# A change to a kernel

A Trainium2 kernel in raw Bass. Each change is traced through the code before it is run; then its result is given, and at the end why.

## The inputs

From the reference program:

~~~python
kernel_name = 'mk_gnn_resnorm_d2_gnn_r64_b9f274'
~~~

The reference program's inputs, by name, type and shape:

~~~text
x: float32 [100000, 128]
src: int32 [25000]
dst: int32 [25000]
edge_attr_3: float32 [25000, 3]
L0_gnn_W1: float32 [128, 131]
L0_gnn_b1: float32 [128]
L0_gnn_W2: float32 [128, 256]
L1_gnn_Wq: float32 [3, 128, 128]
L1_gnn_bq: float32 [3, 128]
L1_gnn_Wk: float32 [3, 128, 128]
L1_gnn_bk: float32 [3, 128]
L1_gnn_Wv: float32 [3, 128, 128]
L1_gnn_bv: float32 [3, 128]
L1_gnn_Ws: float32 [3, 128, 128]
L1_gnn_bs: float32 [3, 128]
~~~

## The kernel

This version passes the check below. Parts that the changes do not touch are left out, as marked.

~~~python
import numpy as np
import concourse.bass as bass
from concourse import mybir
from concourse.alu_op_type import AluOpType as ALU
from contextlib import ExitStack
FP32 = mybir.dt.float32
BF16 = mybir.dt.bfloat16
I32 = mybir.dt.int32
U8 = mybir.dt.uint8
ACT = mybir.ActivationFunctionType
N_NODES, N_EDGES, D = 100000, 25000, 128
P = 128
J = 4
T = P * J
NT = -(-N_EDGES // T)
# ... lines 16 to 18 left out
LAYERS = 3
DENSE_TILES = -(-N_NODES // T)
UNROLL = 4
# ... lines 22 to 27 stand in the diff
def gnn_program(nc, x, xsrc_idx, xdst_idx, slot_ids, dst_pad, wT, w1a, w1b, w2a, w2b,
                wqT, wkT, bq, wv, bv, ws, bs, bs_col, out):
    ctx = ExitStack()
    with ctx:
        def sb(name, shape, dt=FP32):
            return ctx.enter_context(nc.sbuf_tensor(name, shape, dt))
        def pb(name, shape=(P, 512), dt=FP32):
            return ctx.enter_context(nc.psum_tensor(name, list(shape), dt))
        def sem(name):
            return ctx.enter_context(nc.semaphore(name))
# ... lines 38 to 44 left out
        scat_d = nc.dram_tensor("scat_d", (NT, P, J), I32).ap()
        ord_d = nc.dram_tensor("ord_d", (1, NS), U8).ap()
        ident = sb("ident", [P, P])
        one = sb("one", [1, P])
        w1a_s, w2a_s, w2b_s = sb("w1a_s", [P, D]), sb("w2a_s", [P, D]), sb("w2b_s", [P, D])
# ... lines 50 to 59 stand in the diff
        endcol = sb("endcol", [P, NC])
# ... lines 61 to 71 left out
        xr = sb("xr", [P, 4, J, D])
        xT = sb("xT", [P, 2, T])
        yb = sb("yb", [P, J, D])
        x1 = sb("x1", [P, 4, J, D])
# ... lines 76 to 93 stand in the diff
        g2T = sb("g2T", [P, 2, T])
        rr = sb("rr", [P, 4, J, D])
        r1, r2 = rr[:, 0:2], rr[:, 2:4]
        mrow = sb("mrow", [P, 2, J, D])
        sel = sb("sel", [P, 2, J, P])
# ... lines 99 to 105 left out
        wqT_s, wkT_s = sb("wqT_s", [P, LAYERS, D]), sb("wkT_s", [P, LAYERS, D + 1])
        bq_s = sb("bq_s", [P, LAYERS])
        minus = sb("minus", [P, 800])
        lg = sb("lg", [P, 2, J])
# ... lines 110 to 125 stand in the diff
                step(i, i % UNROLL, lambda s, i=i: 0 <= i - s < NT)
            with eng.Fori(LO // UNROLL, HI // UNROLL) as r:
                for u in range(UNROLL):
                    step(r * UNROLL + u, u, lambda s: True)
            for i in range(HI, NT + SMAX):
                step(i, i % UNROLL, lambda s, i=i: 0 <= i - s < NT)
        def settle(eng):
            eng.sem_inc(s_passed, 1)
        def after(eng, chain, n):
            if not (isinstance(n, int) and n <= 0):
                eng.wait_ge(chain, n)
        def count(base, t, k=1):
            return t * k + (base + k)
        def slot_count(base, t, u, ring, by=16):
# ... lines 140 to 165 stand in the diff
                if on(4):
# ... lines 167 to 172 left out
            if on(1):
                t, k = i - 1, (u - 1) % 2
                pe.wait_ge(xT_r, count(b0, t))
# ... lines 176 to 191 stand in the diff
                    mm = nc.tensor.transpose(bank[2][:, j * P:(j + 1) * P], x1[:, k, j, :], ident[:, :])
                mm.then_inc(dC, 1)
            if on(3):
                t, k = i - 3, (u - 3) % 2
                pe.wait_ge(x1T_r, count(b0, t))
                pe.wait_ge(xT_r, count(b0, min(i, NT - 1) if isinstance(i, int) else i))
                if on(4) and not on(0):
                    pe.wait_ge(h1T_r, count(b0, t - 1))
                nc.tensor.matmul(bank[0][:, :], ws_s[:, 0, :], x1T[:, k, :], start=True, stop=True).then_inc(dD, 1)
# ... lines 201 to 220 stand in the diff
                t, k = i, u % 2
                act.wait_ge(dA, count(b0, t))
                if on(2):
                    act.wait_ge(dB, count(b0, t - 2))
# ... lines 225 to 237 left out
            if on(4):
                t, k = i - 4, (u - 4) % 2
                act.wait_ge(dE, count(b0, t))
# ... lines 241 to 305 stand in the diff
        m_out = [sem(f"m_out{k}") for k in range(4)]
        g_in = [sem(f"g_in{k}") for k in range(4)]
        f_in = [sem(f"f_in{k}") for k in range(2)]
# ... lines 309 to 311 left out
        s_e, s_a, s_v = ([sem(f"S_{w}{n}") for n in range(m)] for w, m in (("pe", 8), ("act", 7), ("dve", 1)))
# ... lines 313 to 315 left out
        t_out = [sem(f"t_out{k}") for k in range(2)]
        t_e, t_v = ([sem(f"T_{w}{n}") for n in range(3)] for w in ("pe", "dve"))
        t_a = sem("t_a")
        ai_in = [sem(f"ai_in{k}") for k in range(4)]
# ... lines 320 to 326 stand in the diff
        b_a = sem("b_a")
        bi_in = [sem(f"bi_in{k}") for k in range(4)]
        s_tail, s_row, s_crow, s_col, s_chain = (sem(n) for n in ("s_tail", "s_row", "s_crow", "s_col", "s_chain"))
        s_lt, s_exp, s_al, s_at, s_arg = (sem(n) for n in ("s_lt", "s_exp", "s_al", "s_at", "s_arg"))
        s_p0, s_p1, s_p2, s_ordout, s_ordin, s_scout = (sem(n) for n in ("s_p0", "s_p1", "s_p2", "s_ordout", "s_ordin", "s_scout"))
        s_prep, s_fixi, s_fixg, s_fixw, s_fd, s_fc, s_fo, s_wt = (sem(n) for n in (
            "s_prep", "s_fixi", "s_fixg", "s_fixw", "s_fd", "s_fc", "s_fo", "s_wt"))
# ... lines 334 to 340 stand in the diff
            for s, n in pairs:
# ... lines 342 to 348 stand in the diff
        def a_end(l):
            return ([(ah_out[k], in_slot(4, k, l + 1)) for k in range(4)]
                    + [(as_out[k], in_slot(2, k, l + 1)) for k in range(2)]
# ... lines 352 to 397 left out
        def over_chunks_pe(pe, q, kind, o):
# ... lines 399 to 410 left out
            for k in range(2):
                mm = nc.tensor.matmul(bank[7][0:HC, k:k + 1], crow[0:1, f + k * HC:f + (k + 1) * HC], one[0:1, 0:1],
                                      start=True, stop=True)
# ... lines 414 to 419 stand in the diff
                sp.dma_start(a[:, :], b).then_inc(s_w, 16)
            for a, b in ((ws_s, ws), (wv_s, wv), (wqT_s, wqT), (wkT_s, wkT)):
                sp.dma_start(a[:, :, :], b).then_inc(s_w, 16)
            sp.dma_start(bq_s[:, :], bq).then_inc(s_w, 16)
            sp.dma_start(bscol_s[:, :], bs_col).then_inc(s_w, 16)
            for a, shift in ((dp, 0), (di, 1), (dn, 2)):
# ... lines 426 to 437 stand in the diff
            sp.dma_start(bass.AP(ord_d.tensor, 0, [[P, HC], [HC * P, 2], [1, P]]), ordb[:, :, :]).then_inc(s_ordout, 16)
            sp.wait_ge(s_ordout, 16)
            sp.dma_start(ordrow[:, :], bass.AP(ord_d.tensor, 0, [[0, P], [1, NS]])).then_inc(s_ordin, 16)
# ... lines 441 to 492 left out
            def dst_step(i, u, on):
# ... lines 494 to 507 left out
                if on(1):
                    t, k = i - 1, (u - 1) % 2
                    k4 = (u - 1) % 4
                    sp.wait_ge(tg_in[k4], slot_count(0, t, k4, 4, 128))
# ... lines 512 to 520 stand in the diff
            pipeline(sp, dst_step)
# ... lines 522 to 533 left out
            for l in range(LAYERS):
                fix(l)
                def a_step(i, u, on, l=l):
# ... lines 537 to 550 left out
                    if on(1):
                        t, k = i - 1, (u - 1) % 4
                        sp.wait_ge(ag_in[k], slot_count(in_slot(4, k, l, 64), t, k, 4, 64))
                        settle(sp)
# ... lines 555 to 561 stand in the diff
                        node_store(sp, 3, i, u, on)
                pipeline(sp, a_step)
                wait_all(sp, a_end(l))
# ... lines 565 to 577 stand in the diff
                            sp.wait_ge(b_e[0], count(b0, t - 4))
                            if tail:
                                sp.wait_ge(b_v[2], (t - 4) * KT + (b0 + 2))
# ... lines 581 to 596 left out
        def _(gp):
# ... lines 598 to 630 left out
            def dst_step(i, u, on):
                if on(-1):
                    t, k = i + 1, (u + 1) % 4
                    k2 = (u + 1) % 2
# ... lines 635 to 649 left out
            for l in range(LAYERS):
# ... lines 651 to 654 left out
                def a_step(i, u, on, l=l):
                    if on(-1):
# ... lines 657 to 662 left out
                        for j in range(J):
                            gp.indirect_dma_start(er[:, k, j, 0:D], None, U[l],
                                                  bass.IndirectOffsetOnAxis(gi[:, k, j:j + 1], 0)).then_inc(ag_in[k], 16)
                pipeline(gp, a_step)
                wait_all(gp, a_end(l))
# ... lines 668 to 678 stand in the diff
                                              None, bounds_check=N_NODES - 1, oob_is_err=False).then_inc(s_fin[k2], 16)
            pipeline(gp, out_step)
            wait_all(gp, [(s_fin[k], in_slot(2, k, 1, 64)) for k in range(2)])
        @block.tensor
# ... lines 683 to 691 stand in the diff
                mm = nc.tensor.matmul(bank[6][0:1, n * HC:(n + 1) * HC], ccol[:, n:n + 1], ident[0:HC, 0:HC],
# ... lines 693 to 775 left out
            def dst_step(i, u, on):
# ... lines 777 to 785 left out
                if on(1):
                    t, k, k4 = i - 1, (u - 1) % 2, (u - 1) % 4
# ... lines 788 to 795 left out
                if on(2):
                    t, k = i - 2, u % 2
# ... lines 798 to 804 stand in the diff
                        mm = nc.tensor.matmul(bank[5][:, c], g1T[:, k, c], w2b_s[:, :], start=False, stop=True)
# ... lines 806 to 808 left out
            for l in range(LAYERS):
                b0 = l * NT
                def a_step(i, u, on, l=l, b0=b0):
                    if l == 0:
                        node_pe(pe, 3, i, u, on)
                    if on(1):
                        t, k, k4 = i - 1, (u - 1) % 2, (u - 1) % 4
# ... lines 816 to 823 left out
                    if on(2):
                        t, k = i - 2, u % 2
                        pe.wait_ge(a_a, count(b0, t))
# ... lines 827 to 841 stand in the diff
# ... lines 842 to 850 left out
                def b_step(i, u, on, l=l, b0=b0):
                    if on(1):
                        t, k, k4 = i - 1, (u - 1) % 2, (u - 1) % 4
# ... lines 854 to 873 left out
# ... lines 874 to 886 stand in the diff
                        act.wait_ge(s_e[2], count(0, i - 2))
                    nc.scalar.activation(eT[:, u % 2, :], bank[3][:, :], ACT.Copy).then_inc(s_a[0], 1)
                node_act(act, 1, i, u, on)
# ... lines 890 to 896 stand in the diff
                    if on(3):
                        act.wait_ge(S_out[0][k], slot_count(0, t - 2, k, 2))
                    nc.scalar.activation(mrow[:, k], chunk_rows(bank[4][:, :]), ACT.Relu).then_inc(s_a[1], 1)
# ... lines 900 to 921 left out
                if on(5):
                    t, k = i - 5, (u - 5) % 2
                    act.wait_ge(s_e[7], count(0, t))
                    if on(7):
                        act.wait_ge(S_out[3][k], slot_count(0, t - 2, k, 2))
                    nc.scalar.activation(r2[:, k], chunk_rows(bank[5][:, :]), ACT.Copy).then_inc(s_a[6], 1)
# ... lines 928 to 933 stand in the diff
                    if on(2):
                        act.wait_ge(t_e[2], count(0, i - 2))
                    nc.scalar.activation(eT[:, u % 2, :], bank[3][:, :], ACT.Copy).then_inc(t_a, 1)
# ... lines 937 to 957 stand in the diff
                nc.scalar.activation(va[:, :, :], va[:, :, :], ACT.Exp).then_inc(s_exp, 1)
                def b_step(i, u, on, l=l, b0=b0):
                    if on(2):
                        t, k = i - 2, u % 2
                        act.wait_ge(b_v[2], count(b0, t))
                        if on(4):
                            act.wait_ge(b_out[k], slot_count(in_slot(2, k, l), t - 2, k, 2))
                        nc.scalar.activation(e1[:, k], mrow[:, k], ACT.Relu).then_inc(b_a, 1)
                if l < LAYERS - 1:
# ... lines 967 to 985 stand in the diff
            link(nc.vector.tensor_scalar(notstart[:, :, :], va[:, :, :], -1.0, 1.0, ALU.mult, ALU.add))
            link(nc.vector.tensor_scalar(notlast[:, :, :], last[:, :, :], -1.0, 1.0, ALU.mult, ALU.add))
            link(nc.vector.tensor_scalar(nb[:, :, :], va[:, :, :], -BIG, None, ALU.mult))
# ... lines 989 to 995 left out
            link(nc.vector.reduce_max(ccol[:, 2:4], last[:, :, :], mybir.AxisListType.X))
            link(nc.vector.tensor_scalar(ccol[:, 2:4], ccol[:, 2:4], 0.0, None, ALU.is_equal))
            nc.vector.tensor_copy(va[:, :, :], last[:, :, :]).then_inc(s_p1, 1)
# ... lines 999 to 1010 stand in the diff
            nc.vector.tensor_copy(idx_all[:, :], bank[2][:, 0:NC]).then_inc(s_p2, 1)
            link(nc.vector.tensor_copy(nostart_row[:, :], bank[6][0:1, 0:NC]))
            link(nc.vector.tensor_copy(nolast_row[:, :], bank[6][0:1, NC:2 * NC]))
# ... lines 1014 to 1028 left out
            def src_step(i, u, on):
                node_dve1(dve, 1, i, u, on)
                if on(1):
# ... lines 1032 to 1048 stand in the diff
                if on(0):
# ... lines 1050 to 1053 left out
                if on(1):
# ... lines 1055 to 1060 left out
                    carry(dve, t, k, bank[4], t_v[1], t * 4)
                if on(2):
# ... lines 1063 to 1077 stand in the diff
            dve.wait_ge(s_fd, 16)
            nc.vector.tensor_scalar(alpha_c[:, :], slot_all[:, :], float(NS + 1), None, ALU.add).then_inc(s_fc, 1)
# ... lines 1080 to 1084 left out
            for l in range(LAYERS):
                b0 = l * NT
                def a_step(i, u, on, l=l, b0=b0):
# ... lines 1088 to 1093 left out
                    if on(2):
                        t, k = i - 2, u % 2
                        k4 = (u - 2) % 4
                        at = t * 5 + b0 * 5
# ... lines 1098 to 1100 left out
                        for j in range(J):
                            nc.vector.tensor_tensor_reduce(
                                out=junk[:, j, :], in0=bank[4 + j // 2][:, (j % 2) * (D + 1):(j % 2 + 1) * (D + 1)],
                                in1=er[:, k4, j, :], scale=float(D) ** -0.5, scalar=0.0, op0=ALU.mult, op1=ALU.add,
# ... lines 1105 to 1115 stand in the diff
                wait_all(dve, a_end(l))
# ... lines 1117 to 1132 left out
                def b_step(i, u, on, l=l, b0=b0):
                    tail = l == LAYERS - 1
# ... lines 1135 to 1146 left out
                    if on(2):
                        t, k, k4 = i - 2, u % 2, (u - 2) % 4
# ... lines 1149 to 1155 left out
                        else:
                            at = t * KT + b0
                            after(dve, b_v[2], at)
                            dve.wait_ge(rows_in[k4], slot_count(in_slot(4, k4, 2 + 3 * l), t, k4, 4, 48))
# ... lines 1160 to 1172 stand in the diff
    import numpy as _np
# ... lines 1174 to 1180 left out
    src, dst = get["src"], get["dst"]
# ... lines 1182 to 1213 left out
~~~

## The check

Each version is built for the chip and then run in the instruction-level simulator with its race detector on. The run must end, and the outputs must be finite and agree with the reference within bounds. A version can fail by a data race, a semaphore race, a deadlock, NaN or inf, wrong values, a read of memory that it has not written, or a refusal by the build. The simulator fills memory that was never written with NaN and refuses most reads of bytes that still belong to an earlier tile.

## Change 1, to the kernel above

~~~diff
--- before.py
+++ after.py
@@ -22,6 +22,10 @@
 SMIN, SMAX = -2, 8
 LO = SMAX
 HI = LO + UNROLL * ((NT + SMIN - LO) // UNROLL)
+SPLIT = 96
+SKIP_AT = LAYERS * (D + 1)
+LAST_AT = SKIP_AT + LAYERS * D
+NBIAS = LAST_AT + D
 BIG = 1.0e30
 EPS = 1e-5
 SKIP = 1.0e6
@@ -50,10 +54,9 @@
         w1b_s = sb("w1b_s", [4, D])
         ws_s, wv_s = sb("ws_s", [P, LAYERS, D]), sb("wv_s", [P, LAYERS, D])
         a_s = sb("a_s", [P, LAYERS, D + 1])
-        arow_s = sb("arow_s", [1, LAYERS, D + 1])
         bscol_s = sb("bscol_s", [P, LAYERS])
-        brow_s = sb("brow_s", [P, LAYERS, J, D])
-        b3row_s = sb("b3row_s", [P, J, D])
+        biases = sb("biases", [SPLIT, NBIAS], BF16)
+        parts = sb("parts", [SPLIT, P], BF16)
         ordrow = sb("ordrow", [P, NS], U8)
         firstm = sb("firstm", [P, NS], U8)
         ordcol = sb("ordcol", [P, NC])
@@ -76,18 +79,19 @@
         x1T = sb("x1T", [P, 2, T])
         h1T = sb("h1T", [P, 2, T])
         h2T = sb("h2T", [P, 2, T])
-        zb = sb("zb", [P, J, D])
+        zb = sb("zb", [P, 2, J, D])
         ob = sb("ob", [P, 2, J, D])
         stat = sb("stat", [P, 2, J, 6])
         mv = sb("mv", [P, 2, J, 2])
-        rs, ri = sb("rs", [P, 2, J]), sb("ri", [P, 2, J])
+        rs, ri = sb("rs", [P, 2, J]), sb("ri", [P, 2, 2, J])
+        fbias = sb("fbias", [P, 2, J])
         eps_s = sb("eps_s", [P, 1])
         gi = sb("gi", [P, 4, J], I32)
         gm = sb("gm", [P, 4, J], I32)
         slotv = sb("slotv", [P, 4, J])
         er = sb("er", [P, 4, J, D + 1])
         eT = sb("eT", [P, 2, T])
-        ey = sb("ey", [P, J, D])
+        ey = sb("ey", [P, 2, J, D])
         e1 = sb("e1", [P, 2, J, D])
         e1T = sb("e1T", [P, 2, T])
         g1T = sb("g1T", [P, 2, T])
@@ -110,16 +114,17 @@
         junk = sb("junk", [P, J, D + 1])
         estat = sb("estat", [P, J, 6])
         emv = sb("emv", [P, J, 2])
-        ers, eri = sb("ers", [P, J]), sb("eri", [P, J])
+        ers, eri, ebias = sb("ers", [P, J]), sb("eri", [P, 2, J]), sb("ebias", [P, 2, J])
         bank = [pb(f"bank{k}") for k in range(8)]
         s_w, s_b, s_seg, s_mapset, s_id, s_iota = (sem(n) for n in ("s_w", "s_b", "s_seg", "s_mapset", "s_id", "s_iota"))
         x_in = [sem(f"x_in{k}") for k in range(4)]
         o_out = [sem(f"o_out{k}") for k in range(2)]
         dA, dB, dC, dD, dE, dF = (sem(f"pe_d{n}") for n in "ABCDEF")
         xT_r, x1T_r, h1T_r, h2T_r = (sem(n) for n in ("xT_r", "x1T_r", "h1T_r", "h2T_r"))
-        sqB, sqF = sem("sqB"), sem("sqF")
-        cB, cF = sem("cB"), sem("cF")
-        KB, KF, KT = 5, 6, 6
+        cN = sem("cN")
+        sqN, oN = sem("sqN"), sem("oN")
+        KN, KT = 6, 6
+        Z, Y, X1 = 1, 2, 6
         block = ctx.enter_context(nc.Block())
         def pipeline(eng, step):
             for i in range(SMIN, LO):
@@ -140,26 +145,44 @@
             return (t - u) * (by // ring) + (base + by)
         def in_slot(ring, u, phases, by=16):
             return by * phases * len(range(u, NT, ring))
+        def bias_rows(at, n, copies):
+            return biases[:, at:at + n].unsqueeze(1).broadcast_to([SPLIT, copies, n])
         NODE_PHASES = DENSE_TILES // NT
         def node_row(ph, t):
             return (ph * NT + t) * T if not isinstance(t, int) else min((ph * NT + t) * T, N_NODES - T)
         def rows_of(a, r0):
             return a[bass.ds(r0, T), :].rearrange("(p j) f -> p j f", p=P)
+        def first_part(ph, t, step):
+            return t * KN + (ph * (NT + 4) * KN + step)
+        def last_part(ph, t, step):
+            return t * KN + ((ph * (NT + 4) + 4) * KN + step)
         def node_load(sp, ph, i, u, on):
             if on(-2):
                 t, k = i + 2, (u + 2) % 4
                 if not isinstance(t, int) or t >= 4:
-                    sp.wait_ge(cB, count(ph * NT * KB, t - 4, KB))
+                    sp.wait_ge(cN, first_part(ph, t - 4, Y))
                 sp.dma_start(xr[:, k], rows_of(x, node_row(ph, t))).then_inc(x_in[k], 16)
         def node_store(sp, ph, i, u, on):
-            if on(6):
-                t, k = i - 6, (u - 6) % 2
-                sp.wait_ge(cF, count(ph * NT * KF, t, KF))
+            if on(7):
+                t, k = i - 7, (u - 7) % 2
+                sp.wait_ge(oN, count(ph * NT, t))
                 if isinstance(t, int) and ph * NT + t == DENSE_TILES - 1:
                     sp.wait_ge(o_out[1 - k], in_slot(2, 1 - k, ph + 1))
                 sp.dma_start(rows_of(out, node_row(ph, t)), ob[:, k]).then_inc(o_out[k], 16)
         def node_pe(pe, ph, i, u, on):
             b0 = ph * NT
+            if on(5):
+                t, k = i - 5, (u - 5) % 2
+                pe.wait_ge(h2T_r, count(b0, t))
+                pe.wait_ge(x1T_r, count(b0, min(i - 3, NT - 1) if isinstance(i, int) else i - 3))
+                if on(6) and not on(3):
+                    pe.wait_ge(cN, last_part(ph, t - 1, Z))
+                nc.tensor.matmul(bank[2][:, :].rearrange("p (j f) -> p j f", j=J), parts[:, :],
+                                 bias_rows(LAST_AT, D, J), start=True, stop=False)
+                for j in range(J):
+                    mm = nc.tensor.matmul(bank[2][:, j * P:(j + 1) * P], h2T[:, k, j * P:(j + 1) * P], ws_s[:, 2, :],
+                                          start=False, stop=j == J - 1)
+                mm.then_inc(dF, 1)
             if on(0):
                 t, k = i, u % 4
                 pe.wait_ge(x_in[k], slot_count(in_slot(4, k, ph), t, k, 4))
@@ -176,16 +199,16 @@
                 if on(5):
                     pe.wait_ge(h2T_r, count(b0, i - 5))
                 elif on(2):
-                    pe.wait_ge(cB, (i - 2) * KB + b0 * KB + 1)
+                    pe.wait_ge(cN, first_part(ph, i - 2, Y))
                 for j in range(J):
                     mm = nc.tensor.matmul(bank[1][:, j * P:(j + 1) * P], xT[:, k, j * P:(j + 1) * P], w2a_s[:, :],
                                           start=True, stop=True)
                 mm.then_inc(dB, 1)
             if on(2):
                 t, k = i - 2, (u - 2) % 4
-                pe.wait_ge(cB, count(b0 * KB, t, KB))
-                if on(6):
-                    pe.wait_ge(cF, b0 * KF + (i - 6) * KF + 1)
+                pe.wait_ge(cN, first_part(ph, t, X1))
+                if on(5):
+                    pe.wait_ge(cN, last_part(ph, i - 5, Z))
                 elif on(3):
                     pe.wait_ge(x1T_r, count(b0, i - 3))
                 for j in range(J):
@@ -201,20 +224,10 @@
             if on(4):
                 t, k = i - 4, (u - 4) % 2
                 pe.wait_ge(h1T_r, count(b0, t))
-                pe.wait_ge(cB, (min(i - 1, NT - 1) if isinstance(i, int) else i - 1) * KB + (b0 * KB + 1))
+                pe.wait_ge(cN, first_part(ph, min(i - 1, NT - 1) if isinstance(i, int) else i - 1, Y))
                 if on(5) and not on(1):
                     pe.wait_ge(h2T_r, count(b0, t - 1))
                 nc.tensor.matmul(bank[1][:, :], ws_s[:, 1, :], h1T[:, k, :], start=True, stop=True).then_inc(dE, 1)
-            if on(5):
-                t, k = i - 5, (u - 5) % 2
-                pe.wait_ge(h2T_r, count(b0, t))
-                pe.wait_ge(x1T_r, count(b0, min(i - 2, NT - 1) if isinstance(i, int) else i - 2))
-                if on(6) and not on(2):
-                    pe.wait_ge(cF, b0 * KF + (t - 1) * KF + 1)
-                for j in range(J):
-                    mm = nc.tensor.matmul(bank[2][:, j * P:(j + 1) * P], h2T[:, k, j * P:(j + 1) * P], ws_s[:, 2, :],
-                                          start=True, stop=True)
-                mm.then_inc(dF, 1)
         def node_act(act, ph, i, u, on):
             b0 = ph * NT
             if on(0):
@@ -241,65 +254,77 @@
                 if on(6):
                     act.wait_ge(dF, count(b0, t - 2))
                 nc.scalar.activation(h2T[:, k, :], bank[1][:, :], ACT.Relu, bias=bscol_s[:, 1:2]).then_inc(h2T_r, 1)
-        def moments(dve, src, st, m, chain, at):
+        def node_out(act, ph, i, u, on):
+            if on(6):
+                t, k = i - 6, (u - 6) % 2
+                act.wait_ge(cN, last_part(ph, t, KN))
+                if on(8):
+                    act.wait_ge(o_out[k], slot_count(in_slot(2, k, ph), t - 2, k, 2))
+                for j in range(J):
+                    op = nc.scalar.activation(ob[:, k, j, :], zb[:, k, j, :], ACT.Identity,
+                                              scale=ri[:, (u - 1) % 2, 0, j:j + 1], bias=fbias[:, k, j:j + 1])
+                op.then_inc(oN, 1)
+        def moments(dve, rows, chain, at):
             dve.wait_ge(chain, at)
-            for j in range(J):
-                op = nc.vector.bn_stats(st[:, j, :], src[:, j, :])
+            for src, st, m in rows:
+                for j in range(J):
+                    op = nc.vector.bn_stats(st[:, j, :], src[:, j, :])
             op.then_inc(chain, 1)
             dve.wait_ge(chain, at + 1)
             settle(dve)
-            for j in range(J):
-                op = nc.vector.bn_aggr(m[:, j, :], st[:, j, :])
+            for src, st, m in rows:
+                for j in range(J):
+                    op = nc.vector.bn_aggr(m[:, j, :], st[:, j, :])
             op.then_inc(chain, 1)
-        def root(m, r, done):
-            nc.scalar.activation(r, m[:, :, 1], ACT.Sqrt, bias=eps_s[:, 0:1]).then_inc(done, 1)
-        def normalise(dve, src, dst, m, r, inv, chain, at):
-            nc.vector.reciprocal(inv, r).then_inc(chain, 1)
-            dve.wait_ge(chain, at + 1)
-            for j in range(J):
-                op = nc.vector.tensor_scalar(dst[:, j, :], src[:, j, :], m[:, j, 0:1], inv[:, j:j + 1],
-                                             ALU.subtract, ALU.mult)
-            op.then_inc(chain, 1)
+        def root(variance, r, done):
+            nc.scalar.activation(r, variance, ACT.Sqrt, bias=eps_s[:, 0:1]).then_inc(done, 1)
+        def minus_mean(out, m, inv):
+            return nc.vector.scalar_tensor_tensor(out, m[:, :, 0], -1.0, inv, ALU.mult, ALU.mult)
+        def halves(on):
+            return slice(0 if on(5) else 1, 2 if on(1) else 1)
         def node_sqrt(act, ph, i, u, on):
-            b0 = ph * NT
-            if on(1):
-                act.wait_ge(cB, (i - 1) * KB + (b0 * KB + 3))
-                root(mv[:, 1], rs[:, 1], sqB)
-            if on(5):
-                act.wait_ge(cF, (i - 5) * KF + (b0 * KF + 4))
-                root(mv[:, 0], rs[:, 0], sqF)
+            if on(1) or on(5):
+                act.wait_ge(cN, first_part(ph, i - 1, 4))
+                root(mv[:, halves(on), :, 1], rs[:, halves(on)], sqN)
         def node_dve1(dve, ph, i, u, on):
             b0 = ph * NT
-            if on(1):
-                t, k = i - 1, (u - 1) % 4
-                at = t * KB + b0 * KB
-                after(dve, cB, at)
-                dve.wait_ge(dB, count(b0, t))
-                nc.vector.scalar_tensor_tensor(yb[:, :, :], bank[1][:, :].rearrange("p (j f) -> p j f", j=J), 0.0,
-                                               xr[:, k], ALU.max, ALU.add).then_inc(cB, 1)
-                moments(dve, yb, stat[:, 1], mv[:, 1], cB, at + 1)
+            if not (on(1) or on(5)):
+                return
+            at = first_part(ph, i - 1, 0)
+            after(dve, cN, at)
+            rows = []
             if on(5):
                 t, k4, k2 = i - 5, (u - 5) % 4, (u - 5) % 2
-                at = t * KF + b0 * KF
-                after(dve, cF, at)
                 dve.wait_ge(dF, count(b0, t))
-                nc.vector.tensor_tensor(zb[:, :, :], bank[2][:, :].rearrange("p (j f) -> p j f", j=J),
-                                        x1[:, k4], ALU.add).then_inc(cF, 1)
-                dve.wait_ge(cF, at + 1)
-                nc.vector.tensor_tensor(zb[:, :, :], zb[:, :, :], b3row_s[:, :, :], ALU.add).then_inc(cF, 1)
-                moments(dve, zb, stat[:, 0], mv[:, 0], cF, at + 2)
+                if on(7):
+                    dve.wait_ge(oN, count(b0, t - 2))
+                nc.vector.tensor_tensor(zb[:, k2], bank[2][:, :].rearrange("p (j f) -> p j f", j=J),
+                                        x1[:, k4], ALU.add).then_inc(cN, 1)
+                rows.append((zb[:, k2], stat[:, 0], mv[:, 0]))
+            else:
+                dve.sem_inc(cN, 1)
+            if on(1):
+                dve.wait_ge(dB, count(b0, i - 1))
+                nc.vector.scalar_tensor_tensor(yb[:, :, :], bank[1][:, :].rearrange("p (j f) -> p j f", j=J), 0.0,
+                                               xr[:, (u - 1) % 4], ALU.max, ALU.add).then_inc(cN, 1)
+                rows.append((yb, stat[:, 1], mv[:, 1]))
+            else:
+                dve.sem_inc(cN, 1)
+            moments(dve, rows, cN, at + 2)
         def node_dve2(dve, ph, i, u, on):
-            b0 = ph * NT
+            if not (on(1) or on(5)):
+                return
+            at, r = first_part(ph, i - 1, 0), u % 2
+            dve.wait_ge(sqN, count(ph * (NT + 4), i - 1))
+            nc.vector.reciprocal(ri[:, r, halves(on)], rs[:, halves(on)]).then_inc(cN, 1)
+            dve.wait_ge(cN, at + 5)
+            if on(5):
+                op = minus_mean(fbias[:, (u - 5) % 2], mv[:, 0], ri[:, r, 0])
             if on(1):
-                t, k = i - 1, (u - 1) % 4
-                dve.wait_ge(sqB, count(b0, t))
-                normalise(dve, yb, x1[:, k], mv[:, 1], rs[:, 1], ri[:, 1], cB, t * KB + (b0 * KB + 3))
-            if on(5):
-                t, k2 = i - 5, (u - 5) % 2
-                dve.wait_ge(sqF, count(b0, t))
-                if on(7):
-                    dve.wait_ge(o_out[k2], slot_count(in_slot(2, k2, ph), t - 2, k2, 2))
-                normalise(dve, zb, ob[:, k2], mv[:, 0], rs[:, 0], ri[:, 0], cF, t * KF + (b0 * KF + 4))
+                for j in range(J):
+                    op = nc.vector.tensor_scalar(x1[:, (u - 1) % 4, j, :], yb[:, j, :], mv[:, 1, j, 0:1],
+                                                 ri[:, r, 1, j:j + 1], ALU.subtract, ALU.mult)
+            op.then_inc(cN, 1)
         def edge_rows(a, t, base=0):
             return a[bass.ds(t * T + base, T), :].rearrange("(j p) f -> p j f", p=P)
         i_in = [sem(f"i_in{k}") for k in range(4)]
@@ -320,7 +345,7 @@
         ag_in = [sem(f"ag_in{k}") for k in range(4)]
         ah_out = [sem(f"ah_out{k}") for k in range(4)]
         as_out = [sem(f"as_out{k}") for k in range(2)]
-        a_e, a_v = ([sem(f"A_{w}{n}") for n in range(3)] for w in ("pe", "dve"))
+        a_e, a_v = ([sem(f"A_{w}{n}") for n in range(m)] for w, m in (("pe", 3), ("dve", 2)))
         a_a = sem("a_a")
         b_out = [sem(f"b_out{k}") for k in range(2)]
         b_e, b_v = ([sem(f"B_{w}{n}") for n in range(m)] for w, m in (("pe", 2), ("dve", 3)))
@@ -334,7 +359,9 @@
         s_fin = [sem(f"s_fin{k}") for k in range(2)]
         s_vl = sem("s_vl")
         s_passed = sem("s_passed")
-        S_sq, T_sq, B_sq = sem("S_sq"), sem("T_sq"), sem("B_sq")
+        e_sq = sem("e_sq")
+        e_o = sem("e_o")
+        a_k = sem("a_k")
         def chunk_rows(v):
             return v.rearrange("p (j f) -> p j f", j=J)
         def wait_all(eng, pairs):
@@ -342,7 +369,7 @@
                 eng.wait_ge(s, n)
         def node_end(ph):
             return [(o_out[k], in_slot(2, k, ph + 1)) for k in range(2)]
-        prep_end = [(s_w, 160), (s_p0, 1), (s_prep, 1), (s_ordin, 16), (s_scout, 16), (s_mapset, 16)]
+        prep_end = [(s_w, 160), (s_p0, 2), (s_prep, 1), (s_ordin, 16), (s_scout, 16), (s_mapset, 16)]
         map_end = [(m_out[k], in_slot(4, k, 1, 64)) for k in range(4)] + node_end(0)
         src_end = [(q[k], in_slot(2, k, 1)) for q in S_out for k in range(2)] + node_end(1)
         dst_end = [(q[k], in_slot(2, k, 1)) for q in (t_out, f_out) for k in range(2)] + node_end(2)
@@ -414,6 +441,9 @@
             mm.then_inc(s_col, 1)
         def ends_view(shift):
             return bass.AP(dst_pad.tensor, shift, [[P, HC], [HC * P, 2], [1, P]])
+        bias_raw = sel.rearrange("p a j e -> p (a j e)")[0:SPLIT, 0:NBIAS]
+        bias_rest = rr.rearrange("p a j e -> p (a j e)")[0:SPLIT, 0:NBIAS]
+        bq_wide = x1[:, 0].rearrange("p j f -> p (j f)")[:, 0:LAYERS * SPLIT]
         @block.sync
         def _(sp):
             for a, b in ((w1a_s, w1a), (w1b_s, w1b), (w2a_s, w2a), (w2b_s, w2b)):
@@ -426,12 +456,8 @@
                 sp.dma_start(a[:, :, :], ends_view(shift)).then_inc(s_seg, 16)
             sp.dma_start(slot_all[:, :].rearrange("p (t j) -> p t j", j=J),
                          slot_ids.rearrange("t p j -> p t j")).then_inc(s_seg, 16)
-            for l in range(LAYERS):
-                for j in range(J):
-                    sp.dma_start(brow_s[:, l, j, :],
-                                 bass.AP(bs.tensor, l * D, [[0, P], [1, D]])).then_inc(s_b, 16)
-                    sp.dma_start(mrow[:, 0, j, :] if l == 0 else mrow[:, 1, j, :] if l == 1 else r1[:, 0, j, :],
-                                 bass.AP(bv.tensor, l * D, [[0, P], [1, D]])).then_inc(s_b, 16)
+            sp.dma_start(bias_raw[:, SKIP_AT:LAST_AT], bass.AP(bs.tensor, 0, [[0, SPLIT], [1, LAYERS * D]])).then_inc(s_b, 16)
+            sp.dma_start(bias_rest[:, 0:LAYERS * D], bass.AP(bv.tensor, 0, [[0, SPLIT], [1, LAYERS * D]])).then_inc(s_b, 16)
             sp.wait_ge(s_p0, 1)
             sp.dma_start(map_d.rearrange("(p n) o -> p (n o)", p=125), minus[0:125, :]).then_inc(s_mapset, 16)
             sp.wait_ge(s_p1, 1)
@@ -512,9 +538,9 @@
                     settle(sp)
                     sp.dma_start(found_d[bass.ds(t, 1)].rearrange("o p j -> p (o j)"), found[:, k, :]).then_inc(
                         f_out[k], 16)
-                if on(3):
-                    t, k = i - 3, (u - 3) % 2
-                    sp.wait_ge(t_v[2], count(0, t, 5))
+                if on(4):
+                    t, k = i - 4, u % 2
+                    sp.wait_ge(e_o, count(0, t))
                     settle(sp)
                     sp.dma_start(edge_rows(U[0], t), e1[:, k]).then_inc(t_out[k], 16)
                 node_store(sp, 2, i, u, on)
@@ -555,7 +581,7 @@
                         sp.dma_start(edge_rows(hs_d, t), er[:, k, :, 0:D]).then_inc(ah_out[k], 16)
                     if on(3):
                         t, k = i - 3, (u - 3) % 2
-                        sp.wait_ge(a_v[2], count(b0, t))
+                        sp.wait_ge(a_k, count(b0, t))
                         settle(sp)
                         sp.dma_start(edge_rows(skip_d, t), mrow[:, k]).then_inc(as_out[k], 16)
                     if l == 0:
@@ -565,13 +591,6 @@
                 def b_step(i, u, on, l=l):
                     b0 = l * NT
                     tail = l == LAYERS - 1
-                    if tail and on(-2):
-                        t, k = i + 2, (u + 2) % 4
-                        if not isinstance(t, int) or t >= 4:
-                            sp.wait_ge(s_fin[k % 2], slot_count(0, t - 4, k % 2, 2, 64))
-                            settle(sp)
-                        sp.dma_start(gi[:, k, :], scat_d[bass.ds(t, 1)].rearrange("o p j -> p (o j)")).then_inc(
-                            bi_in[k], 16)
                     if on(-2):
                         t, k = i + 2, (u + 2) % 4
                         if not isinstance(t, int) or t >= 4:
@@ -668,11 +687,11 @@
                 if l < LAYERS - 1:
                     wait_all(gp, b_end(l))
             def out_step(i, u, on):
-                if on(3):
-                    t, k = i - 3, (u - 3) % 4
-                    k2 = (u - 3) % 2
+                if on(4):
+                    t, k = i - 4, u % 4
+                    k2 = u % 2
                     gp.wait_ge(bi_in[k], slot_count(0, t, k, 4))
-                    gp.wait_ge(b_v[2], t * KT + ((LAYERS - 1) * NT + KT))
+                    gp.wait_ge(e_o, count(NT, t))
                     settle(gp)
                     for j in range(J):
                         gp.indirect_dma_start(out, bass.IndirectOffsetOnAxis(gi[:, k, j:j + 1], 0), e1[:, k2, j, :],
@@ -683,9 +702,11 @@
         def _(pe):
             pe.wait_ge(s_id, 5)
             pe.wait_ge(s_w, 160)
+            pe.wait_ge(s_p0, 2)
             for l in range(LAYERS):
                 nc.tensor.matmul(bank[l][:, 0:D + 1], wqT_s[:, l, :], wkT_s[:, l, :], start=True, stop=True)
-                mm = nc.tensor.matmul(bank[3 + l][0:1, 0:D + 1], bq_s[:, l:l + 1], wkT_s[:, l, :], start=True, stop=True)
+                mm = nc.tensor.matmul(bank[3 + l][0:SPLIT, 0:D + 1], bq_wide[:, l * SPLIT:(l + 1) * SPLIT], wkT_s[:, l, :],
+                                      start=True, stop=True)
             mm.then_inc(s_wt, 1)
             pe.wait_ge(s_p1, 1)
             for n in range(4):
@@ -798,7 +819,7 @@
                     pe.wait_ge(t_a, count(0, t))
                     pe.wait_ge(t_v[1], count(0, t, 4))
                     if on(3):
-                        pe.wait_ge(t_v[2], count(0, t - 1, 5))
+                        pe.wait_ge(t_v[2], (t - 1) * 5 + 1)
                     for j in range(J):
                         c = slice(j * P, (j + 1) * P)
                         nc.tensor.matmul(bank[5][:, c], eT[:, k, c], w2a_s[:, :], start=True, stop=False)
@@ -827,15 +848,20 @@
                         if on(3):
                             pe.wait_ge(a_v[0], count(b0 * 5, t - 1, 5) - 1)
                         for j in range(J):
-                            ps = bank[4 + j // 2][:, (j % 2) * (D + 1):(j % 2 + 1) * (D + 1)]
-                            nc.tensor.matmul(ps, eT[:, k, j * P:(j + 1) * P], a_s[:, l, :], start=True, stop=False)
-                            mm = nc.tensor.matmul(ps, one[0:1, :], arow_s[0:1, l, :], start=False, stop=True)
+                            ps = bank[4 + j // 2][:, 0:2 * (D + 1)].rearrange("p (j f) -> p j f", j=2)
+                            if j % 2 == 0:
+                                nc.tensor.matmul(ps, parts[:, :], bias_rows(l * (D + 1), D + 1, 2),
+                                                 start=True, stop=False)
+                            mm = nc.tensor.matmul(ps[:, j % 2, :], eT[:, k, j * P:(j + 1) * P], a_s[:, l, :],
+                                                  start=False, stop=j % 2 == 1)
                         mm.then_inc(a_e[1], 1)
                         if on(3):
-                            pe.wait_ge(a_v[2], count(b0, t - 1))
+                            pe.wait_ge(a_k, count(b0, t - 1))
+                        nc.tensor.matmul(chunk_rows(bank[6][:, :]), parts[:, :], bias_rows(SKIP_AT + l * D, D, J),
+                                         start=True, stop=False)
                         for j in range(J):
                             mm = nc.tensor.matmul(bank[6][:, j * P:(j + 1) * P], eT[:, k, j * P:(j + 1) * P],
-                                                  ws_s[:, l, :], start=True, stop=True)
+                                                  ws_s[:, l, :], start=False, stop=j == J - 1)
                         mm.then_inc(a_e[2], 1)
                 pipeline(pe, a_step)
                 wait_all(pe, a_end(l))
@@ -874,13 +900,20 @@
                 wait_all(pe, b_end(l))
         @block.scalar
         def _(act):
+            def edge_out(k):
+                for j in range(J):
+                    op = nc.scalar.activation(e1[:, k, j, :], ey[:, k, j, :], ACT.Identity,
+                                              scale=eri[:, k, j:j + 1], bias=ebias[:, k, j:j + 1])
+                op.then_inc(e_o, 1)
             wait_all(act, prep_end)
             def map_step(i, u, on):
+                node_out(act, 0, i, u, on)
                 node_act(act, 0, i, u, on)
                 node_sqrt(act, 0, i, u, on)
             pipeline(act, map_step)
             wait_all(act, map_end)
             def src_step(i, u, on):
+                node_out(act, 1, i, u, on)
                 if on(0):
                     act.wait_ge(s_e[0], count(0, i))
                     if on(2):
@@ -890,7 +923,7 @@
                 node_sqrt(act, 1, i, u, on)
                 if on(1):
                     act.wait_ge(s_v[0], (i - 1) * 5 + 3)
-                    root(emv, ers[:, :], S_sq)
+                    root(emv[:, :, 1], ers[:, :], e_sq)
                 if on(1):
                     t, k = i - 1, (u - 1) % 2
                     act.wait_ge(s_e[1], count(0, t))
@@ -928,6 +961,13 @@
             pipeline(act, src_step)
             wait_all(act, src_end)
             def dst_step(i, u, on):
+                if on(3):
+                    t, k = i - 3, (u - 3) % 2
+                    act.wait_ge(t_v[2], count(0, t, 5))
+                    if on(5):
+                        act.wait_ge(t_out[k], slot_count(0, t - 2, k, 2))
+                    edge_out(k)
+                node_out(act, 2, i, u, on)
                 node_act(act, 2, i, u, on)
                 if on(0):
                     act.wait_ge(t_e[0], count(0, i))
@@ -937,21 +977,29 @@
                 node_sqrt(act, 2, i, u, on)
                 if on(2):
                     act.wait_ge(t_v[2], (i - 2) * 5 + 3)
-                    root(emv, ers[:, :], T_sq)
+                    root(emv[:, :, 1], ers[:, :], e_sq)
             pipeline(act, dst_step)
             wait_all(act, dst_end)
             for l in range(LAYERS):
                 b0 = l * NT
                 def a_step(i, u, on, l=l, b0=b0):
                     if l == 0:
+                        node_out(act, 3, i, u, on)
                         node_act(act, 3, i, u, on)
-                        node_sqrt(act, 3, i, u, on)
                     if on(1):
                         t, k = i - 1, (u - 1) % 2
                         act.wait_ge(a_e[0], count(b0, t))
                         if on(3):
                             act.wait_ge(a_e[2], count(b0, t - 2))
                         nc.scalar.activation(eT[:, k, :], bank[3][:, :], ACT.Copy).then_inc(a_a, 1)
+                    if l == 0:
+                        node_sqrt(act, 3, i, u, on)
+                    if on(2):
+                        t, k = i - 2, u % 2
+                        act.wait_ge(a_e[2], count(b0, t))
+                        if on(4):
+                            act.wait_ge(as_out[k], slot_count(in_slot(2, k, l), t - 2, k, 2))
+                        nc.scalar.activation(mrow[:, k], chunk_rows(bank[6][:, :]), ACT.Copy).then_inc(a_k, 1)
                 pipeline(act, a_step)
                 wait_all(act, a_end(l))
                 act.wait_ge(s_arg, l + 1)
@@ -967,19 +1015,41 @@
                     pipeline(act, b_step)
                     wait_all(act, b_end(l))
             def out_step(i, u, on):
+                if on(1):
+                    t, k = i - 1, (u - 1) % 4
+                    if not isinstance(t, int) or t >= 4:
+                        act.wait_ge(s_fin[k % 2], slot_count(0, t - 4, k % 2, 2, 64))
+                        settle(act)
+                    act.dma_start(gi[:, k, :], scat_d[bass.ds(t, 1)].rearrange("o p j -> p (o j)")).then_inc(bi_in[k], 16)
+                if on(3):
+                    t, k = i - 3, (u - 3) % 2
+                    act.wait_ge(b_v[2], t * KT + ((LAYERS - 1) * NT + KT))
+                    if on(5):
+                        act.wait_ge(s_fin[k], slot_count(0, t - 2, k, 2, 64))
+                    edge_out(k)
                 if on(2):
                     act.wait_ge(b_v[2], (i - 2) * KT + ((LAYERS - 1) * NT + 4))
-                    root(emv, ers[:, :], B_sq)
+                    root(emv[:, :, 1], ers[:, :], e_sq)
             pipeline(act, out_step)
         @block.vector
         def _(dve):
-            steps = [0]
+            steps = [1]
             def link(op):
                 steps[0] += 1
                 op.then_inc(s_vl, 1)
                 dve.wait_ge(s_vl, steps[0])
             nc.vector.memset(eps_s[:, :], EPS)
             nc.vector.memset(minus[:, :], -1.0).then_inc(s_p0, 1)
+            nc.vector.memset(parts[:, :], 0.0).then_inc(s_vl, 1)
+            dve.wait_ge(s_vl, 1)
+            for k in range(0, SPLIT, 32):
+                nc.vector.memset(parts[k:k + 1, :], 1.0)
+            dve.wait_ge(s_w, 160)
+            dve.wait_ge(s_p0, 1)
+            for l in range(LAYERS):
+                op = nc.vector.tensor_scalar(bq_wide[:, l * SPLIT:(l + 1) * SPLIT], minus[:, 0:SPLIT], 0.0, bq_s[:, l:l + 1],
+                                             ALU.mult, ALU.add)
+            op.then_inc(s_p0, 1)
             dve.wait_ge(s_seg, 64)
             link(nc.vector.tensor_tensor(va[:, :, :], di[:, :, :], dp[:, :, :], ALU.not_equal))
             link(nc.vector.tensor_tensor(last[:, :, :], di[:, :, :], dn[:, :, :], ALU.not_equal))
@@ -999,12 +1069,18 @@
             dve.wait_ge(s_wt, 1)
             for l in range(LAYERS):
                 nc.vector.tensor_copy(a_s[:, l, :], bank[l][:, 0:D + 1])
-                op = nc.vector.tensor_copy(arow_s[0:1, l, :], bank[3 + l][0:1, 0:D + 1])
+                op = nc.vector.tensor_copy(bias_raw[:, l * (D + 1):(l + 1) * (D + 1)], bank[3 + l][0:SPLIT, 0:D + 1])
             op.then_inc(s_wt, 1)
-            dve.wait_ge(s_b, 16 * 2 * LAYERS * J)
-            link(nc.vector.tensor_copy(b3row_s[:, :, :], brow_s[:, LAYERS - 1]))
-            for l, b in enumerate((mrow[:, 0], mrow[:, 1], r1[:, 0])):
-                link(nc.vector.tensor_tensor(brow_s[:, l], brow_s[:, l], b, ALU.add))
+            dve.wait_ge(s_b, 32)
+            link(nc.vector.tensor_copy(bias_raw[:, LAST_AT:], bias_raw[:, LAST_AT - D:LAST_AT]))
+            link(nc.vector.tensor_tensor(bias_raw[:, SKIP_AT:LAST_AT], bias_raw[:, SKIP_AT:LAST_AT],
+                                         bias_rest[:, 0:LAYERS * D], ALU.add))
+            link(nc.vector.tensor_copy(biases[:, :], bias_raw))
+            link(nc.vector.tensor_tensor(bias_rest, bias_raw, biases[:, :], ALU.subtract))
+            nc.vector.tensor_copy(biases[32:64, :], bias_rest[32:64, :])
+            link(nc.vector.tensor_copy(biases[64:96, :], bias_rest[64:96, :]))
+            link(nc.vector.tensor_tensor(bias_raw[64:96, :], bias_rest[64:96, :], biases[64:96, :], ALU.subtract))
+            link(nc.vector.tensor_copy(biases[64:96, :], bias_raw[64:96, :]))
             dve.wait_ge(s_wt, 3)
             link(nc.vector.tensor_copy(ordcol[:, :], bank[0][:, 0:NC]))
             link(nc.vector.tensor_copy(endcol[:, :], bank[1][:, 0:NC]))
@@ -1032,17 +1108,22 @@
                     t = i - 1
                     after(dve, s_v[0], t * 5)
                     dve.wait_ge(s_e[2], count(0, t))
-                    nc.vector.scalar_tensor_tensor(ey[:, :, :], chunk_rows(bank[5][:, :]), 0.0, er[:, (u - 1) % 4, :, 0:D],
+                    nc.vector.scalar_tensor_tensor(ey[:, 0], chunk_rows(bank[5][:, :]), 0.0, er[:, (u - 1) % 4, :, 0:D],
                                                    ALU.max, ALU.add).then_inc(s_v[0], 1)
-                    moments(dve, ey, estat, emv, s_v[0], t * 5 + 1)
+                    moments(dve, [(ey[:, 0], estat, emv)], s_v[0], t * 5 + 1)
                 node_dve2(dve, 1, i, u, on)
                 if on(1):
                     t, k = i - 1, (u - 1) % 2
-                    dve.wait_ge(S_sq, count(0, t))
+                    dve.wait_ge(e_sq, count(0, t))
                     if on(3):
                         dve.wait_ge(S_out[1][k], slot_count(0, t - 2, k, 2))
                         dve.wait_ge(s_e[3], count(0, t - 2))
-                    normalise(dve, ey, e1[:, k], emv, ers[:, :], eri[:, :], s_v[0], t * 5 + 3)
+                    nc.vector.reciprocal(eri[:, 0], ers[:, :]).then_inc(s_v[0], 1)
+                    dve.wait_ge(s_v[0], t * 5 + 4)
+                    for j in range(J):
+                        op = nc.vector.tensor_scalar(e1[:, k, j, :], ey[:, 0, j, :], emv[:, j, 0:1], eri[:, 0, j:j + 1],
+                                                     ALU.subtract, ALU.mult)
+                    op.then_inc(s_v[0], 1)
             pipeline(dve, src_step)
             wait_all(dve, src_end)
             def dst_step(i, u, on):
@@ -1063,15 +1144,15 @@
                     t, k = i - 2, u % 2
                     after(dve, t_v[2], t * 5)
                     dve.wait_ge(t_e[2], count(0, t))
-                    nc.vector.scalar_tensor_tensor(ey[:, :, :], chunk_rows(bank[5][:, :]), 0.0, er[:, (u - 2) % 4, :, 0:D],
+                    if on(4):
+                        dve.wait_ge(e_o, count(0, t - 2))
+                    nc.vector.scalar_tensor_tensor(ey[:, k], chunk_rows(bank[5][:, :]), 0.0, er[:, (u - 2) % 4, :, 0:D],
                                                    ALU.max, ALU.add).then_inc(t_v[2], 1)
-                    moments(dve, ey, estat, emv, t_v[2], t * 5 + 1)
-                if on(2):
-                    t, k = i - 2, u % 2
-                    dve.wait_ge(T_sq, count(0, t))
-                    if on(4):
-                        dve.wait_ge(t_out[k], slot_count(0, t - 2, k, 2))
-                    normalise(dve, ey, e1[:, k], emv, ers[:, :], eri[:, :], t_v[2], t * 5 + 3)
+                    moments(dve, [(ey[:, k], estat, emv)], t_v[2], t * 5 + 1)
+                    dve.wait_ge(e_sq, count(NT, t))
+                    nc.vector.reciprocal(eri[:, k], ers[:, :]).then_inc(t_v[2], 1)
+                    dve.wait_ge(t_v[2], t * 5 + 4)
+                    minus_mean(ebias[:, k], emv, eri[:, k]).then_inc(t_v[2], 1)
                 node_dve2(dve, 2, i, u, on)
             pipeline(dve, dst_step)
             wait_all(dve, dst_end)
@@ -1105,11 +1186,6 @@
                                 accum_out=lg[:, k, j:j + 1]).then_inc(a_v[0], 1)
                         dve.wait_ge(a_v[0], at + 4)
                         nc.vector.tensor_copy(logit_c[:, bass.ds(t * J, J)], lg[:, k, :]).then_inc(a_v[0], 1)
-                        dve.wait_ge(a_e[2], count(b0, t))
-                        if on(4):
-                            dve.wait_ge(as_out[k], slot_count(in_slot(2, k, l), t - 2, k, 2))
-                        nc.vector.tensor_tensor(mrow[:, k], chunk_rows(bank[6][:, :]), brow_s[:, l], ALU.add).then_inc(
-                            a_v[2], 1)
                     if l == 0:
                         node_dve2(dve, 3, i, u, on)
                 pipeline(dve, a_step)
@@ -1160,13 +1236,14 @@
                             nc.vector.tensor_tensor(mrow[:, 0], chunk_rows(bank[4][:, :]), xr[:, k4], ALU.add).then_inc(
                                 b_v[2], 1)
                             dve.wait_ge(b_v[2], at + 1)
-                            nc.vector.tensor_tensor(ey[:, :, :], mrow[:, 0], x1[:, k4], ALU.add).then_inc(b_v[2], 1)
                             if on(4):
-                                dve.wait_ge(s_fin[k], slot_count(0, t - 2, k, 2, 64))
-                            dve.wait_ge(b_v[2], at + 2)
-                            moments(dve, ey, estat, emv, b_v[2], at + 2)
-                            dve.wait_ge(B_sq, count(0, t))
-                            normalise(dve, ey, e1[:, k], emv, ers[:, :], eri[:, :], b_v[2], at + 4)
+                                dve.wait_ge(e_o, count(NT, t - 2))
+                            nc.vector.tensor_tensor(ey[:, k], mrow[:, 0], x1[:, k4], ALU.add).then_inc(b_v[2], 1)
+                            moments(dve, [(ey[:, k], estat, emv)], b_v[2], at + 2)
+                            dve.wait_ge(e_sq, count(2 * NT, t))
+                            nc.vector.reciprocal(eri[:, k], ers[:, :]).then_inc(b_v[2], 1)
+                            dve.wait_ge(b_v[2], at + 5)
+                            minus_mean(ebias[:, k], emv, eri[:, k]).then_inc(b_v[2], 1)
                 pipeline(dve, b_step)
                 wait_all(dve, b_end(l))
 def kernel(**inputs):
~~~

### Trace

1. Hunks in order.
- Constants: `SPLIT` = 96, `SKIP_AT` = 387, `LAST_AT` = 771, `NBIAS` = 899.
- SBUF: `arow_s`, `brow_s`, `b3row_s` go. `biases` and `parts` (bf16) and `fbias` come. `zb`, `ey`, `ri`, `eri` gain a slot and `ebias` is new.
- Semaphores: `cB`/`cF` merge into `cN`, `sqB`/`sqF` into `sqN`. `oN`, `e_sq`, `e_o`, `a_k` are new.
- node_pe: the on(5) block moves first and gains a bias matmul in bank 2.
- `node_out` on ScalarE writes `ob`.
- dve1/dve2 are merged per trip, with `sem_inc` standing in for an absent half.
- Setup: split biases built in `sel` and `rr`, `bq_wide` in `x1`.
- dst/out: new `e_o` chain; the output phase's `gi` load moves to ScalarE.
- a_step: bias matmuls in banks 4 to 6, and ScalarE copies bank 6.

2. Sizes. `sel` has 2·4·128 = 1024 columns, above 899. `x1[:, 0]` has 512, above 3·96 = 288. SBUF removed is 1548 + 6144 + 2048 bytes. Added is 1798 + 256 + 2048 + 2048 and some small slots, so the total falls.

3. Are the split biases right? Columns 0:387 come from banks 3 to 5, 387:771 from the DMA plus `bias_rest`, and 771:899 from a copy taken before the add. Rows 0:32 hold the high part. Rows 32:64 hold bf16 of the remainder, and rows 64:96 bf16 of what that leaves. `parts` is 1 on rows 0, 32 and 64, so the matmul sums three parts. Partition starts are 0, 32 and 64, and both inputs of each tensor_tensor start in one quadrant. `s_b` is 2·16 = 32. Other prep uses of `sel`, `rr` or `x1` may lie in left-out lines.

4. `bq_wide`: VectorE waits `s_w` 160 and `s_p0` 1, writes three slices, and raises `s_p0` to 2. PE waits for 2. `steps = [1]` matches the one `s_vl` increment from the `parts` memset.

5. PSUM groups. Bank 4 + j//2 takes a start matmul over 258 columns, then two accumulating matmuls with stop at j%2 == 1. Banks 2 and 6 take a 512-column start matmul and four accumulations. One start per bank clears the bits once, and the accumulating parts then add, which agrees with the Trainium skill on PSUM. Widths stay at or below 512.

6. Node counts. NT = 49, LO = 8, HI = 44, DENSE_TILES = 196 = 4·49. VectorE trips run i = 1..53, which is NT+4. Each gives 1+1+2+1+1 = 6 increments, equal to `KN`. Trip i starts at (i-1)·6 + ph·318. `last_part(t)` with t = i-5 names the same trip. X1 = 6 is the final step.

7. Slots. At i = 10 VectorE writes `zb[1]`, `fbias[1]`, `ri[0]`. Their former reader is node_out of t = 3, and on(7) waits `oN` for t-2 = 3. node_out at i = 11 reads `ri[(u-1)%2]` = slot 0 and `fbias` slot 5%2 = 1, both as written. `ob` is guarded by `o_out`, and the store waits `oN`. `x1` slot (u-1)%4 is read by Z of the same trip before it is rewritten, and `cN` at+5 lies between.

8. Deadlock? PE's on(5) needs `h2T_r` and `x1T_r` for i-3, both products of ScalarE step i-1. PE then raises dF and dB. VectorE trip i needs those and `oN` for i-7, given by ScalarE step i-1. ScalarE's on(4) needs dE, PE's dE needs Y of trip i, and Y needs no ScalarE work of step i. No cycle appears.

9. Edge chains. t_v[2] gives 1+2+1+1 = 5. The tail b_v[2] gives 1+1+2+1+1 = 6 = `KT`, from base 98. `e_sq` bases 0, NT and 2·NT fit three phases; `e_o` bases 0 and NT fit two. In dst, `ey` slot reuse waits `e_o` for t-2, and `e1` reuse waits `t_out`. In the tail, `e1` waits `s_fin` and `gi` waits `s_fin` for t-4; gp uses slot i-4 modulo 4 against that load. Mrow in a_step waits `as_out`, and bank 6 waits `a_k` for t-1. These close.

10. Do the `sem_inc` substitutes keep the order of `cN`? In trips 1..4 the code waits for at, does `dve.sem_inc(cN, 1)`, and Y follows. Only one later operation can give at+2, so filling is sound.

11. Draining is the reverse. At i = 50, phase 0, at = 294, on(1) is false and on(5) true. VectorE issues `nc.vector.tensor_tensor(zb[:, k2], bank[2]..., x1[:, k4], ALU.add).then_inc(cN, 1)`. `dve.sem_inc(cN, 1)` follows with no wait between. The Trainium skill on PSUM says semaphore operations run on the sequencer, which waits only for dispatch of earlier engine work, not completion. So the bare increment can bring `cN` to 295 while the add still reads bank 2.

12. Does anyone wait for 295? PE at i = 50: on(2) holds (48 < 49) and on(5) holds, so `pe.wait_ge(cN, last_part(ph, i - 5, Z))` is 45·6 + 24 + 1 = 295. PE then transposes `x1` into bank 2. At i = 52 and 53, `on(6) and not on(3)` waits Z of trips 51 and 52, again followed by a bare increment. PE's other waits there (`x1T_r`, `h2T_r`, X1 of trip 49) do not cover the reading of bank 2 by the add. Either increment can meet the wait.

13. Is `moments` hurt as well? It waits for at+2, which needs both increments, so the statistics are safe. Only the Z waits are exposed, in every phase's drain. A full trip has Z then Y, two engine operations in order, and stays sound.

14. Weighing: arithmetic, slots, space and bank groups all hold. The weak place is the drain, where the add's increment and the bare `sem_inc` on `cN` are unordered and PE waits on the value between them. The expected report is a semaphore race on `cN` near i = 50 of phase 0, with the bank 2 overlap as its consequence. Some doubt remains over whether the simulator runs `sem_inc` after earlier engine work, in which case the version would pass.

Verdict before the run: it fails with a semaphore race (chance of passing: 38 in 100).

### Result

The version failed with a semaphore race.

~~~text
SemaphoreRace: PE (I-6005) waits for semaphore $122 cN >= 295, which can be met by DVE (I-15225) (incremented it to 295) and also by DVE (I-15226) (incremented it to 296): on hardware the wait may pass after either.
~~~

## Trying a fix

Steps 11 and 12 found it: PE's Z wait at i = 50 in phase 0 is for 45·6 + 24 + 1 = 295. DVE (I-15225) is the add into `zb`, and (I-15226) the bare `dve.sem_inc(cN, 1)` that reaches 296. The repair can order the second increment after the first.

~~~diff
--- before.py
+++ after.py
@@ -310,4 +310,5 @@
                 rows.append((yb, stat[:, 1], mv[:, 1]))
             else:
+                dve.wait_ge(cN, at + 1)
                 dve.sem_inc(cN, 1)
             moments(dve, rows, cN, at + 2)
~~~

With on(1) false, on(5) must hold, so the add alone supplies at + 1 and the new wait can end. The bare increment then comes after the add's, and 296 can no longer stand in for 295. All four drains in every phase share this line. The fill's bare increment already follows the wait for at. `KN` stays 6 and no space changes. The main risk is a later fault in the edge chains or the output phase, which this early report hid. Chance of passing: 76 in 100.

The patched version passed the check.

The run confirms that the race on `cN` is gone and that no other fault showed; the patched version was not run on a chip. The patch cures the fault and gives up no overlap: `moments` waits for `at + 2` next anyway. One detail in the forecast is off: "The fill's bare increment already follows the wait for at". In phase 0, trip 1 has at = 0, so `after` emits no wait, and nothing earlier needs one.

## Why change 1 failed

The deciding rule comes from the Trainium skill on PSUM: a semaphore operation runs on the sequencer, which waits only for earlier instructions to be dispatched.

A chip could be harmed. PE could transpose into bank 2 while VectorE still reads it, which the same page describes as a collision with wrong data (not run). Before the change, `cF` was counted only by increments attached to engine operations.

The trace in hindsight. The forecast before the run was right. Steps 11 and 12 decided it, and they hold. The doubt in step 14, whether the simulator orders `sem_inc` behind earlier engine work, is settled for the check: its race detector does not. Step 10 is off in one detail: in trip 1 of phase 0 `at` is 0, so the code does not wait there. Its claim that the opposite order in trips 1..4 is sound agrees with the patched version, which left that branch alone and passed. Step 3 left open other setup uses of `sel`, `rr` and `x1` in left-out lines; the patched version's pass showed no fault there in the simulator.

To carry over. When a bare `sem_inc` stands in a counted chain, check every wait that counts the increment of an engine operation issued before it. Where both increments are 1 and the waiter's other waits do not cover the operation, the bare increment can stand in for the operation's completion unless it is ordered after that operation's increment, or after the wait itself, or the wait needs both increments.
